# A change to a kernel

A Trainium2 kernel in raw Bass. Each change is traced through the code before it is run; then its result is given, and at the end why.

## The inputs

From the reference program:

~~~python
kernel_name = 'mk_adaln_d1_jaxref_r4_08cac4'
~~~

The reference program's inputs, by name, type and shape:

~~~text
L0_attn_X: float32 [2, 2048, 512]
L0_attn_S_n: float32 [2, 512]
L0_attn_W_Q: float32 [512, 512]
L0_attn_hh_b: float32 [512]
L0_attn_gn_weight: float32 [512]
L0_attn_gn_bias: float32 [512]
L0_ffn_lut: float32 [16]
L0_ffn_gate_idx: int32 [1376, 512]
L0_ffn_up_idx: int32 [1376, 512]
L0_ffn_down_idx: int32 [512, 1376]
L0_c: float32 [2, 512]
L0_wmod: float32 [512, 3072]
~~~

## The kernel

This version passes the check below. Parts that the changes do not touch are left out, as marked.

~~~python
from contextlib import ExitStack, contextmanager
import numpy as np
import concourse.bass as bass
from concourse import mybir
F32 = mybir.dt.float32
F16 = mybir.dt.float16
I32 = mybir.dt.int32
ALU = mybir.AluOpType
ACT = mybir.ActivationFunctionType
AX = mybir.AxisListType.X
RMAX = bass.bass_isa.ReduceOp.max
P = 128
BATCH, T, C = 2, 2048, 512
BLK = 512
A = BLK // P
K = C // P
NB = T // BLK
F = 1376
J = -(-F // P)
F_LAST = F - (J - 1) * P
GRP, GSZ = 32, 16
ROPE = 64
S = 2
G = BATCH * NB // S
LUT = 16
EPS = 1e-5
RSQRT_SEED = float(0x5F3759DF)
EXP1 = float(1 << 23)
SA, CA, GA, SB, CB, GB = range(6)
NCH = 3 * J
AHEAD = 4
SUMMED = AHEAD * NB + 6
POOL_PAIRS = 2
V, HALF = LUT // 2, P // 2
SPLIT = ((0, 0), (0, 1), (1, 0))
class Steps:
    def __init__(self, eng, sem):
        self.eng, self.sem, self.base, self.n = eng, sem, 0, 0
    def mark(self, ins):
        ins.then_inc(self.sem, 1)
        self.n += 1
    def wait(self):
        self.eng.wait_ge(self.sem, self.base + self.n)
    def step(self, ins):
        self.mark(ins)
        self.wait()
    @contextmanager
    def loop(self, first, end, per):
        start = self.base + self.n
        with self.eng.Fori(first, end) as i:
            self.base, self.n = start + (i - first) * per, 0
            yield i
            assert self.n == per, self.n
        self.base, self.n = start + (end - first) * per, 0
def reach(eng, sem, value):
    if not isinstance(value, int) or value > 0:
        eng.wait_ge(sem, value)
def build(nc, x, wq, hh_b, gn_w, gn_b, lut, idx, c_t, wmod, cos, sin, out):
    x2_dram = nc.dram_tensor("x2_dram", (BATCH, NB, P, A * C), F32, kind="Internal").ap()
# ... lines 60 to 62 left out
    with ExitStack() as ctx:
        def sb(name, shape, dt):
            return ctx.enter_context(nc.sbuf_tensor(name, shape, dt))
        def sem(name):
            return ctx.enter_context(nc.semaphore(name))
        w_all = sb("w_all", [P, 2 * NCH * BLK], F16)
        W = [w_all[:, h * NCH * BLK:(h + 1) * NCH * BLK] for h in range(2)]
        MOD_AT = (0, 8, NCH, 16, NCH + 16, NCH + 24)
        DIAG_AT = 24
        mod_w = [w_all[:, at * BLK:at * BLK + 2 * K * C].bitcast(F32).rearrange("p (k n) -> p k n", k=K)
                 for at in MOD_AT]
        diag = w_all[:, DIAG_AT * BLK:DIAG_AT * BLK + V * P].rearrange("p (v n) -> p v n", v=V)
        hid = [sb(f"hid{h}", [P, J * S * BLK], F16) for h in range(2)]
        h2 = [sb(f"h2_{h}", [P, S, K, BLK], F16) for h in range(2)]
        work = sb("work", [P, 2 * A * C], F32)
        H = work[:, 0:A * C].rearrange("p (a n) -> p a n", a=A)
        hq_all = work[:, A * C:2 * A * C].bitcast(F16)
        hq = [hq_all[:, h * K * BLK:(h + 1) * K * BLK].rearrange("p (k n) -> p k n", k=K) for h in range(2)]
        R = [sb(f"R{i}", [P, A * C], F32) for i in range(2)]
# ... lines 82 to 84 left out
        WQ = [sb(f"WQ{h}", [P, K, C], F16) for h in range(2)]
        cosT = sb("cosT", [P, T // P * (ROPE // 2)], F32)
        sinT = sb("sinT", [P, T // P * (ROPE // 2)], F32)
        hhS = sb("hhS", [P, C], F32)
        gaB = sb("gaB", [P, BATCH, C], F32)
        gbB = sb("gbB", [P, BATCH, C], F32)
        sg = sb("sg", [P, S, BLK], F32)
        ident = sb("ident", [P, P], F32)
        vec = sb("vec", [P, 5, K, BATCH], F32)
        gnw = sb("gnw", [P, K], F32)
        gnb = sb("gnb", [P, K], F32)
        cT = sb("cT", [P, K, BATCH], F32)
        lutS = sb("lutS", [P, LUT], F32)
        lutH = sb("lutH", [P, 2, LUT], F32)
        lut16 = sb("lut16", [P, LUT], F16)
        lutQ = sb("lutQ", [P, 2, LUT // 2], F32)
        esel = sb("esel", [P, P // 2], F32)
        shift = sb("shift", [P, 1], F32)
# ... lines 103 to 105 left out
        ls = sb("ls", [P, 5, A], F32)
        gs = sb("gs", [P, 4, A * GRP], F32)
        col = sb("col", [P, 16], F32)
        hd = sb("hd", [P, S, BLK], F32)
        ps = ctx.enter_context(nc.psum_tensor("ps", [P, 8 * BLK], F32))
        def bank(i):
            return ps[:, i * BLK:(i + 1) * BLK]
        GU, TB, QY = (0, 1, 2, 3), (4, 5), (6, 7)
        def part(t, i):
            return t[:, i * BLK:(i + 1) * BLK]
        onehot = [hid[i][:, 0:LUT * BLK].rearrange("p (v h n) -> p v h n", v=V, h=2) for i in range(2)]
        idx_sum = [hid[i][:, LUT * BLK:(LUT + 4) * BLK].bitcast(I32).rearrange("p (h n) -> p h n", h=2)
                   for i in range(2)]
        idx16 = [hid[i][:, (LUT + 4) * BLK:(LUT + 6) * BLK].rearrange("p (h n) -> p h n", h=2) for i in range(2)]
        h2_f32 = h2[0].rearrange("p s k n -> p (s k n)").bitcast(F32)
        bias_rows = [[part(h2_f32, i) for i in range(2)],
                     [hid[i][:, (J - 1) * S * BLK:].bitcast(F32) for i in range(2)]]
        idx_sel = [h32[:, i].bitcast(I32) for i in range(2)]
        bit = [sq[:, i].bitcast(I32) for i in range(2)]
        mask = [xa[:, i].bitcast(I32) for i in range(3)]
        pairs = [[part(work, g) for g in range(8)], [part(R[g // 4], g % 4) for g in range(8)]]
        (c_wqmax, c_wqall, c_sq, c_isq, c_s, c_is, c_sh, c_kappa, c_kappa2, c_e, c_tmp) = \
            (col[:, i:i + 1] for i in range(11))
        def idx_loaded(w, par):
            if isinstance(w, int) and w < SUMMED:
                return 16 * (w - par) + 32
            return 8 * (w - par) + 16 + 8 * SUMMED
        x_in = sem("x_in"); x_in_h = sem("x_in_h"); rows_in = [sem("rows_in0"), sem("rows_in1")]
        wq_in = sem("wq_in"); const_in = sem("const_in"); rope_in = sem("rope_in")
        mod_in = [sem(f"mod_in{s}") for s in range(6)]
        idx_in = [sem("idx_in0"), sem("idx_in1")]
        x2_out = sem("x2_out"); x2_rest = sem("x2_rest"); y_out = [sem("y_out0"), sem("y_out1")]
        id_zero = sem("id_zero"); id_ready = sem("id_ready"); wq_all = sem("wq_all")
        dstep = sem("dstep")
        silu_c = sem("silu_c"); vec_mm = sem("vec_mm"); row_mm = sem("row_mm")
        vec_ready = sem("vec_ready"); row_ready = sem("row_ready")
        wq_max = sem("wq_max"); wq_ready = sem("wq_ready")
        ln_stats = sem("ln_stats"); xn_ready = sem("xn_ready"); xt_ready = sem("xt_ready")
        h32_ready = sem("h32_ready"); hi_ready = sem("hi_ready"); lo_ready = sem("lo_ready")
        q_ready = sem("q_ready"); q_taken = sem("q_taken"); pre_tanh = sem("pre_tanh"); tanh_ready = sem("tanh_ready")
        centered = sem("centered"); squared = sem("squared"); sq_summed = sem("sq_summed")
        g_ready = sem("g_ready"); gt_ready = sem("gt_ready"); x2_ready = sem("x2_ready")
# ... lines 148 to 157 left out
        SELECT_AFTER = [u * 7 // 4 for u in range(NCH - SUMMED)]
        LN_A = [0, 1, 2, 3, 8, 9, 10, 11]
        LN_B = [4, 5, 6, 7, 12, 13, 14, 15]
        R_A = [0, 1, 2, 3, 6, 7, 8, 9]
        R_D = [4, 5, 10, 11, 12, 13, 14, 15]
        @block.sync
        def _(sp):
            def load_x(src, m, tile=xa):
                reach(sp, xt_ready, K * m if tile is xa else 0)
                sp.dma_start(tile[:], src).then_inc(x_in if tile is xa else x_in_h, 16)
            def load_idx(w, par):
                if isinstance(w, int) and w < SUMMED:
                    reach(sp, idx16_ready, w - 1)
                    for d in range(2):
                        sp.dma_start(idx_sum[par][d * HALF:(d + 1) * HALF],
                                     idx[w].rearrange("(h p) n -> p h n", h=2)).then_inc(idx_in[par], 16)
                else:
                    reach(sp, idx_used, w - 1 - SUMMED)
                    sp.dma_start(idx_sel[par], idx[w] if isinstance(w, int) else
                                 idx[bass.ds(w, 1)].squeeze(0)).then_inc(idx_in[par], 16)
            def load_rows(r, src):
                sp.dma_start(R[r].rearrange("p (q n) -> p q n", q=A), src).then_inc(rows_in[r], 16)
            def rows_of_block(b, q):
                return x.rearrange("b (m p q) n -> b q p m n", p=P, q=A)[b, q]
            def x2_of_block(b, q):
                return x2_dram.rearrange("b m p (q n) -> b q p m n", q=A)[b, q]
            sp.dma_start(cT[:], c_t).then_inc(const_in, 16)
            sp.dma_start(lutS[:], lut.partition_broadcast(P)).then_inc(const_in, 16)
            sp.dma_start(hhS[:], hh_b.partition_broadcast(P)).then_inc(const_in, 16)
# ... lines 187 to 190 left out
            def load_mod(s):
                sp.dma_start(mod_w[s], mod_v[s]).then_inc(mod_in[s], 16)
            load_mod(SA)
            sp.dma_start(wq_f32, wq.rearrange("(k p) n -> p k n", p=P)).then_inc(wq_in, 16)
# ... lines 195 to 236 left out
            def load_ffn_block(blk):
                load_x(x2_rows[blk // NB, blk % NB], LN_B[blk])
            def out_rows_of(g, s, first):
                blk = g * S + s
                with sp.Fori(first, first + A // 2) as q:
                    sp.wait_ge(o_ready, blk * A + q + 1)
                    sp.dma_start(out_rows[blk // NB, blk % NB, :, bass.ds(q, 1), :].squeeze(1),
                                 R[R_D[blk] % 2][:, bass.ds(q * C, C)]).then_inc(y_out[R_D[blk] % 2], 16)
            def down_io(g):
                for s in range(S):
                    out_rows_of(g, s, 0)
                    if g + 1 < G and s == 0:
                        load_ffn_block((g + 1) * S + 1)
                    if g == 0 and s == 1:
                        load_x(x_toks[1, 0], LN_A[NB])
                    if g == 1 and s == 1:
                        load_ffn_block(3 * S)
                    out_rows_of(g, s, A // 2)
            def load_down_rows(g, s):
                blk = g * S + s
                if g >= 2:
                    sp.wait_ge(y_out[R_D[blk] % 2], 16 * A * (blk // 2))
                load_rows(R_D[blk] % 2, x2_rows[blk // NB, blk % NB])
            for g in range(G):
# ... lines 261 to 263 left out
                if g == 1:
                    for q in range(NB):
# ... lines 266 to 276 left out
                        sp.dma_start(x2_of_block(1, q), R[R_A[n] % 2].rearrange("p (q n) -> p q n", q=A)) \
                          .then_inc(x2_out, 16)
                    sp.wait_ge(x2_out, 16 * BATCH * NB)
                    load_ffn_block(2 * S)
                for s in range(S):
                    load_down_rows(g, s)
                down_io(g)
            for r in range(2):
                sp.wait_ge(y_out[r], 16 * A * BATCH * NB // 2)
        @block.gpsimd
        def _(pool):
            nc.gpsimd.memset(ident[:], 0.0).then_inc(id_zero, 1)
            pool.wait_ge(id_zero, 1)
            nc.gpsimd.affine_select(out=ident[:], in_=ident[:], compare_op=ALU.not_equal, fill=1.0, base=0,
                                    pattern=[[-1, P]], channel_multiplier=1).then_inc(id_ready, 1)
            pool.wait_ge(id_ready, 1)
            nc.gpsimd.tensor_tensor(esel[:], ident[:, 0:HALF], ident[:, HALF:P], ALU.add).then_inc(esel_ready, 1)
            pool.wait_ge(esel_ready, 1)
            pool.wait_ge(lut_split, 1)
# ... lines 296 to 302 left out
            def split_lo(m, hi, lo):
                for k in range(K):
                    pool.wait_ge(hi_ready, K * m + k + 1)
                    nc.gpsimd.tensor_tensor(lo[:, k], h32[:, k % 2], hi[:, k], ALU.subtract).then_inc(lo_ready, 1)
            def half_idx(w, par):
                reach(pool, onehot_ready, w - 1)
                pool.wait_ge(idx_in[par], idx_loaded(w, par))
                nc.gpsimd.tensor_scalar(idx16[par], idx_sum[par], shift[:], None, ALU.add).then_inc(idx16_ready, 1)
            def some_pairs(w, par):
                pool.wait_ge(bit_ready, w - SUMMED + 1)
                pool.wait_ge(w_built, w - 1)
                for g in range(POOL_PAIRS):
                    ins = nc.gpsimd.tensor_scalar(pairs[par][g], bit[par], lutD[:, g:g + 1],
                                                  lutS[:, 2 * g:2 * g + 1], ALU.mult, ALU.add)
                ins.then_inc(pool_pairs, 1)
            def table_lo(w, par):
                pool.wait_ge(w_hi, w - SUMMED + 1)
                hi, lo = (W[h][:, bass.ds(w * BLK, BLK)] for h in range(2))
                nc.gpsimd.tensor_tensor(lo, pairs[par][0], hi, ALU.subtract).then_inc(w_built, 1)
            def add_bias_rows(n, b):
                r = R_A[n] % 2
                pool.wait_ge(rows_in[r], 16 * (R_A[n] // 2 + 1))
                for k in range(K):
                    Rk, bias = R[r][:, k * C:(k + 1) * C], bias_rows[b][k % 2]
                    reach(pool, rows_added, K * n + k - 1)
                    nc.gpsimd.tensor_scalar(bias, gaB[:, b], gnb[:, k:k + 1], None, ALU.mult).then_inc(rows_bias, 1)
                    pool.wait_ge(rows_bias, K * n + k + 1)
                    nc.gpsimd.tensor_tensor(Rk, Rk, bias, ALU.add).then_inc(rows_added, 1)
# ... lines 331 to 373 left out
        def _(act):
            def norm(m, x_=xa):
                act.wait_ge(ln_stats, m + 1)
                for a in range(A):
                    ins = nc.scalar.activation(x_[:, a], x_[:, a], ACT.Identity,
                                               bias=ls[:, 3, a:a + 1], scale=ls[:, 2, a:a + 1])
                ins.then_inc(xn_ready, 1)
            def affine(m, scale, shift, b, dest, dest_free, banks=TB, halves=(0, 1)):
                for k2 in (2 * h for h in halves):
                    for k in (k2, k2 + 1):
                        act.wait_ge(xt_ready, K * m + k + 1)
                        reach(act, lo_ready, K * m + max(k - 1, 0))
                        nc.scalar.activation(h32[:, k % 2], bank(banks[k % len(banks)]), ACT.Identity,
                                             bias=vec[:, shift, k, b:b + 1], scale=vec[:, scale, k, b:b + 1]) \
                          .then_inc(h32_ready, 1)
                    for k in (k2, k2 + 1):
                        act.wait_ge(h32_ready, K * m + k + 1)
                        if k == 0:
                            dest_free()
                        nc.scalar.activation(dest[:, k], h32[:, k % 2], ACT.Copy).then_inc(hi_ready, 1)
            def tanh(n, a):
                act.wait_ge(pre_tanh, A * n + a + 1)
                nc.scalar.activation(H[:, a], H[:, a], ACT.Tanh, scale=c_isq).then_inc(tanh_ready, 1)
            def square(n, a):
                act.wait_ge(centered, A * n + a + 1)
                reach(act, sq_summed, A * n + max(a - 1, 0))
                nc.scalar.activation(sq[:, a % 2], H[:, a], ACT.Square).then_inc(squared, 1)
            def silu(g, j, s):
                u = (g * J + j) * S + s
                act.wait_ge(gu_ready, u + 1)
                reach(act, hd_ready, u - 1)
                nc.scalar.activation(sg[:, s], bank(GU[2 * s]), ACT.Silu, scale=c_is).then_inc(silu_ready, 1)
            def hid_hi(g, j, s):
                u = (g * J + j) * S + s
                act.wait_ge(hd_ready, u + 1)
                nc.scalar.activation(hid[0][:, bass.ds((j * S + s) * BLK, BLK)], hd[:, s], ACT.Copy) \
                  .then_inc(hid_hi_ready, 1)
            def summed_out(w, par):
                act.wait_ge(w_sum, w + 1)
                for half in range(2):
                    rows = slice(half * HALF, (half + 1) * HALF)
                    for h in range(2):
                        ins = nc.scalar.activation(W[h][rows, bass.ds(w * BLK, BLK)],
                                                   bank(GU[2 * par + half])[h * HALF:(h + 1) * HALF], ACT.Copy)
                ins.then_inc(w_built, 1)
            def pair_tables(w, par):
                act.wait_ge(bit_ready, w - SUMMED + 1)
                act.wait_ge(w_built, w - 1)
                for g in range(POOL_PAIRS, 8):
                    ins = nc.scalar.activation(pairs[par][g], bit[par], ACT.Identity,
                                               bias=lutS[:, 2 * g:2 * g + 1], scale=lutD[:, g:g + 1])
                ins.then_inc(pairs_ready, 1)
            act.wait_ge(const_in, 80)
            nc.scalar.activation(cT[:], cT[:], ACT.Silu).then_inc(silu_c, 1)
            norm(0)
            act.wait_ge(vec_ready, 1)
            affine(0, CA, SA, 0, hq[0], lambda: None)
            def attn_block(q, last):
                w = AHEAD * q
                tanh(q, 0); tanh(q, 1); square(q, 0); tanh(q, 2); square(q, 1)
                if not last:
                    norm(q + 1)
                tanh(q, 3)
                summed_out(w, 0)
                square(q, 2); square(q, 3)
                summed_out(w + 1, 1)
                if not last:
                    affine(q + 1, CA, SA, 0, hq[0], lambda: act.wait_ge(q_ready, A * q + A))
                summed_out(w + 2, 0)
                summed_out(w + 3, 1)
            with act.Fori(0, NB - 1) as q:
                attn_block(q, False)
            attn_block(NB - 1, True)
            w = AHEAD * NB
            summed_out(w, 0)
            summed_out(w + 1, 1)
            act.wait_ge(vec_ready, 2)
            summed_out(w + 2, 0)
            norm(LN_B[0])
            affine(LN_B[0], CB, SB, 0, h2[0][:, 0], lambda: None)
            norm(LN_B[1], H)
            for h in range(2):
                affine(LN_B[1], CB, SB, 0, h2[0][:, 1], lambda: None, halves=(h,))
                summed_out(w + 3 + h, 1 - h)
            summed_out(w + 5, 1)
# ... lines 459 to 468 left out
            def gate_units(g, first, end):
                with act.Fori(first, end) as j:
                    for s in range(S):
                        silu(g, j, s)
                        hid_hi(g, j, s)
            for g in range(G):
                if g == 1:
# ... lines 476 to 479 left out
                    def attn_unit_silu(q, i):
                        silu(g, 2 + 2 * q + i // S, i % S)
                    def attn_unit_hi(q, i):
                        hid_hi(g, 2 + 2 * q + i // S, i % S)
                    def attn_block(q, last):
                        n, m = NB + q, LN_A[NB] + q
                        tanh(n, 0); tanh(n, 1); square(n, 0); tanh(n, 2); square(n, 1)
                        if not last:
                            norm(m + 1)
                        tanh(n, 3)
                        attn_unit_silu(q, 0)
                        square(n, 2)
                        attn_unit_silu(q, 1)
                        for h in range(2):
                            if not last:
                                affine(m + 1, CA, SA, 1, hq[0], lambda: act.wait_ge(q_ready, A * n + A), halves=(h,))
                            if h == 0:
                                square(n, 3)
                        attn_unit_hi(q, 0); attn_unit_hi(q, 1)
                        for i in range(2, 2 * S):
                            attn_unit_silu(q, i); attn_unit_hi(q, i)
# ... lines 501 to 512 left out
        def _(dve):
# ... lines 514 to 516 left out
            def alone():
                v.memset(col[:, 15:16], 0.0)
# ... lines 519 to 532 left out
            def stats(m, x_=xa):
                if x_ is xa:
                    late = not isinstance(m, int) or m > LN_B[1]
                    dve.wait_ge(x_in, 16 * m + (0 if late else 16))
                else:
                    dve.wait_ge(x_in_h, 16)
                for a in range(A):
                    ins = v.bn_stats(st[:, a], x_[:, a])
                step(ins)
                alone()
                for a in range(A):
                    ins = v.bn_aggr(mv[:, a], st[:, a])
                step(ins)
                reach(dve, xn_ready, m)
                step(v.tensor_scalar(ls[:, 0], mv[:, :, 1], EPS, None, ALU.add))
                rsqrt(ls[:, 0], ls[:, 1], ls[:, 2])
                v.scalar_tensor_tensor(ls[:, 3], mv[:, :, 0], -1.0, ls[:, 2], ALU.mult, ALU.mult) \
                 .then_inc(ln_stats, 1)
            def rope_relu(n, q, a):
                reach(dve, pre_tanh, A * n + a)
                dve.wait_ge(q_ready, A * n + a + 1)
                Q = bank(QY[a % 2])
# ... lines 555 to 565 left out
                v.scalar_tensor_tensor(H[:, a, ROPE:], Q[:, ROPE:], 0.0, hhS[:, ROPE:], ALU.max, ALU.add) \
                 .then_inc(q_taken, 1)
                v.scalar_tensor_tensor(H[:, a, 0:ROPE], gs2[:, 0:ROPE], 0.0, hhS[:, 0:ROPE],
                                       ALU.max, ALU.add).then_inc(pre_tanh, 1)
            def center(n, a):
                dve.wait_ge(tanh_ready, A * n + a + 1)
                Hg = H[:, a].rearrange("p (g e) -> p g e", e=GSZ)
                sums = gs[:, 0, a * GRP:(a + 1) * GRP]
                step(v.tensor_reduce(sums, Hg, axis=AX, op=ALU.add))
                v.scalar_tensor_tensor(Hg, sums.unsqueeze(2).broadcast_to((P, GRP, GSZ)), -1.0 / GSZ, Hg,
                                       ALU.mult, ALU.add) \
                 .then_inc(centered, 1)
            def sum_squares(n, a):
                dve.wait_ge(squared, A * n + a + 1)
                v.tensor_reduce(gs[:, 1, a * GRP:(a + 1) * GRP], sq[:, a % 2].rearrange("p (g e) -> p g e", e=GSZ),
                                axis=AX, op=ALU.add).then_inc(sq_summed, 1)
            def group_scale(n, b, masks_par=None):
                dve.wait_ge(sq_summed, A * n + A)
                step(v.tensor_scalar(gs[:, 1], gs[:, 1], 1.0 / GSZ, EPS, ALU.mult, ALU.add))
                rsqrt(gs[:, 1], gs[:, 2], gs[:, 3], masks_par)
                r = gs[:, 3].rearrange("p (a g) -> p a g", a=A)
                ga = vec[:, GA, :, b].unsqueeze(2).broadcast_to((P, A, GRP))
                step(v.tensor_tensor(r, r, ga, ALU.mult))
                Hg = H.rearrange("p a (g e) -> p (a g) e", e=GSZ)
                v.tensor_tensor(Hg, Hg, gs[:, 3].unsqueeze(2).broadcast_to((P, A * GRP, GSZ)), ALU.mult) \
                 .then_inc(g_ready, 1)
            def residual(n, r):
                dve.wait_ge(rows_added, K * (n + 1))
                for k in range(K):
                    Rk = R[r][:, k * C:(k + 1) * C]
                    dve.wait_ge(gt_ready, K * n + k + 1)
                    v.scalar_tensor_tensor(Rk, bank(TB[k % 2]), gnw[:, k:k + 1], Rk, ALU.mult, ALU.add) \
                     .then_inc(x2_ready, 1)
            def masks(w, par):
                masks_free(w)
                for v_ in range(V):
                    entry_mask(par, v_)
            def masks_free(w):
                reach(dve, w_sum, w - 1)
                dve.wait_ge(idx16_ready, w + 1)
            def entry_mask(par, v_):
                ins = v.tensor_scalar(onehot[par][:, v_], idx16[par], float(v_), None, ALU.is_equal)
                if v_ == V - 1:
                    ins.then_inc(onehot_ready, 1)
            def low_bit(w, par):
                dve.wait_ge(idx_in[par], idx_loaded(w, par))
                v.tensor_scalar(bit[par], idx_sel[par], 1, None, ALU.bitwise_and).then_inc(bit_ready, 1)
            def build_chunk(w, par, more=True):
                for i in range(3):
                    ins = v.tensor_scalar(mask[i], idx_sel[par], 2 << i, None, ALU.bitwise_and)
# ... lines 616 to 628 left out
            def hidden(g, j, s):
                u = (g * J + j) * S + s
                reach(dve, hid_ready, u - 1)
                dve.wait_ge(silu_ready, u + 1)
                v.scalar_tensor_tensor(hd[:, s], bank(GU[2 * s + 1]), c_kappa, sg[:, s], ALU.mult, ALU.mult) \
                 .then_inc(hd_ready, 1)
            def hid_lo(g, j, s):
                u = (g * J + j) * S + s
                dve.wait_ge(hid_hi_ready, u + 1)
                at = bass.ds((j * S + s) * BLK, BLK)
                v.tensor_tensor(hid[1][:, at], hd[:, s], hid[0][:, at], ALU.subtract).then_inc(hid_ready, 1)
            def down_out(g, s, q, b, par):
                d = (g * S + s) * A + q
                r = R_D[g * S + s] % 2
                dve.wait_ge(y_ready, d + 1)
                step(v.scalar_tensor_tensor(hd[:, par], bank(QY[par]), c_kappa2, gbB[:, b], ALU.mult, ALU.mult))
                Rq = R[r][:, bass.ds(q * C, C)]
                v.tensor_tensor(Rq, hd[:, par], Rq, ALU.add).then_inc(o_ready, 1)
            dve.wait_ge(const_in, 80)
            gs2 = gs[:, 2]
            def magnitude(dst, src):
                step(v.tensor_scalar(dst.bitcast(I32), src.bitcast(I32), 0x7FFFFFFF, None, ALU.bitwise_and))
            def exponent(dst, src, lowest, highest):
                step(v.tensor_scalar(dst.bitcast(I32), src.bitcast(I32), 0x7F800000, None, ALU.bitwise_and))
                step(v.tensor_scalar(dst.bitcast(I32), dst.bitcast(I32), lowest * EXP1, highest * EXP1,
                                     ALU.max, ALU.min))
            def field(dst, src, times, plus):
                step(v.tensor_scalar(dst.bitcast(I32), src.bitcast(I32), float(times), plus * EXP1,
                                     ALU.mult, ALU.add))
# ... lines 658 to 687 left out
            v.tensor_scalar(hhS[:], hhS[:], c_sq, None, ALU.mult)
            step(v.tensor_scalar(wq_s, wq_f32, c_sq, None, ALU.mult))
            step(v.tensor_scalar(WQ[0].rearrange("p k n -> p (k n)"), wq_s, 1.0, None, ALU.mult))
            v.tensor_tensor(WQ[1].rearrange("p k n -> p (k n)"), wq_s, WQ[0].rearrange("p k n -> p (k n)"),
                            ALU.subtract).then_inc(wq_ready, 1)
            vps = bank(QY[1])[:, 0:5 * K * BATCH].rearrange("p (s k b) -> p s k b", s=5, k=K)
            gate_ps = bank(GU[3])[:, 0:5 * K * BATCH].rearrange("p (s k b) -> p s k b", s=5, k=K)
            def gate_of(dst, src, tmp, tmp2):
                v.tensor_scalar(tmp, src, 0.0, 2.0, ALU.is_ge, ALU.mult)
                magnitude(tmp2, src)
                step(v.tensor_scalar(tmp2, tmp2, 0.25, None, ALU.max))
                return v.scalar_tensor_tensor(dst, tmp, 1.0, tmp2, ALU.subtract, ALU.mult)
            dve.wait_ge(vec_mm, 1)
            v.tensor_copy(vec[:, SA], vps[:, SA])
            v.tensor_scalar(vec[:, CA], vps[:, CA], 1.0, None, ALU.add).then_inc(vec_ready, 1)
            dve.wait_ge(rope_in, 32)
            def gates_of_attn():
                dve.wait_ge(vec_mm, 2)
                flat = lambda t: t.rearrange("p k b -> p (k b)")
                step(gate_of(flat(vec[:, GA]), flat(gate_ps[:, GA]), gs[:, 3, 0:K * BATCH],
                             gs[:, 3, K * BATCH:2 * K * BATCH]))
                for b in range(BATCH):
                    dve.wait_ge(row_mm, b + 1)
                    step(gate_of(gaB[:, b], bank(GU[b]), hd[:, 0], hd[:, 1]))
                    ins = v.memset(col[:, 14:15], 0.0)
                ins.then_inc(row_ready, 1)
            masks(0, 0)
            gates_of_attn()
            def scales_of_ffn():
                dve.wait_ge(vec_mm, 3)
                v.tensor_copy(vec[:, SB], vps[:, SB])
                v.tensor_scalar(vec[:, CB], vps[:, CB], 1.0, None, ALU.add).then_inc(vec_ready, 1)
            def attn_block(q, half, last):
                w = AHEAD * q
                masks(w + 1, 1)
                rope_relu(q, q, 0); rope_relu(q, q, 1); center(q, 0); rope_relu(q, q, 2); center(q, 1)
                if not last:
                    stats(q + 1)
                rope_relu(q, q, 3)
                sum_squares(q, 0); center(q, 2); sum_squares(q, 1); center(q, 3)
                if not last:
                    masks(w + 2, 0)
                sum_squares(q, 2); sum_squares(q, 3)
                if last:
                    group_scale(q, 0)
                    masks(w + 2, 0)
                else:
                    masks_free(w + 3)
                    group_scale(q, 0, 1)
                    masks(w + 4, 0)
                if q == NB - 2:
                    scales_of_ffn()
                residual(q, half)
                if last:
                    masks(w + 3, 1)
                    masks(w + 4, 0)
            for q in range(NB):
                attn_block(q, q % 2, q == NB - 1)
            w = AHEAD * NB
            masks(w + 1, 1)
            masks(w + 2, 0)
            stats(LN_B[0])
            masks(w + 3, 1)
            stats(LN_B[1], H)
            masks(w + 4, 0)
            masks(w + 5, 1)
            for b in range(BATCH):
                dve.wait_ge(row_mm, BATCH + b + 1)
                step(gate_of(gbB[:, b], bank(QY[b]), hd[:, 0], hd[:, 1]))
            low_bit(SUMMED, SUMMED % 2)
            w = SUMMED
            for u in range(S * J):
                hidden(0, u // S, u % S)
                if u in SELECT_AFTER:
                    build_chunk(w, w % 2, w + 1 < NCH)
# ... lines 763 to 767 left out
            def gate_units(g, first, end):
                with steps.loop(first, end, 0) as j:
                    for s in range(S):
                        hidden(g, j, s)
                        hid_lo(g, j, s)
            for g in range(G):
                b = g * S // NB
                if g == 1:
                    stats(LN_A[NB])
                    gate_units(g, 0, 2)
                    def attn_hidden(q, i):
                        hidden(g, 2 + 2 * q + i // S, i % S)
                    def attn_lo(q, i):
                        hid_lo(g, 2 + 2 * q + i // S, i % S)
                    def attn_block(q, half, last):
                        n, m = NB + q, LN_A[NB] + q
                        rope_relu(n, q, 0); rope_relu(n, q, 1); center(n, 0); rope_relu(n, q, 2); center(n, 1)
                        if not last:
                            stats(m + 1)
                        rope_relu(n, q, 3)
                        sum_squares(n, 0); center(n, 2); sum_squares(n, 1); center(n, 3)
                        attn_hidden(q, 0)
                        sum_squares(n, 2); sum_squares(n, 3)
                        attn_hidden(q, 1)
                        group_scale(n, 1)
                        attn_lo(q, 0); attn_lo(q, 1)
                        attn_hidden(q, 2); attn_lo(q, 2)
                        residual(n, half)
                        attn_hidden(q, 3); attn_lo(q, 3)
# ... lines 797 to 811 left out
        def _(pe):
            def transpose_x(m, a_blocks, x_=xa, banks=TB):
                pe.wait_ge(xn_ready, m + 1)
                for k in range(K):
                    if k == 0:
                        reach(pe, h32_ready, K * m)
                        reach(pe, x2_ready, K * a_blocks)
                    if k >= len(banks):
                        pe.wait_ge(h32_ready, K * m + k - 1)
                    for a in range(A):
                        ins = nc.tensor.transpose(bank(banks[k % len(banks)])[:, a * P:(a + 1) * P],
                                                  x_[:, a, k * P:(k + 1) * P], ident[:])
                    ins.then_inc(xt_ready, 1)
            def project(n, m, y_before):
                pe.wait_ge(lo_ready, K * (m + 1))
                reach(pe, o_ready, y_before)
                for a in range(A):
                    reach(pe, q_taken, A * n + max(a - 1, 0))
                    for k in range(K):
                        for i, (wp, hp) in enumerate(SPLIT):
                            ins = nc.tensor.matmul(bank(QY[a % 2]), hq[hp][:, k, a * P:(a + 1) * P], WQ[wp][:, k],
                                                   start=(k == 0 and i == 0), stop=(k == K - 1 and i == 2))
                    ins.then_inc(q_ready, 1)
            def transpose_g(n, m):
                pe.wait_ge(g_ready, n + 1)
                pe.wait_ge(h32_ready, K * (m + 1))
                for k in range(K):
                    if k >= 2:
                        pe.wait_ge(x2_ready, K * n + k - 1)
                    for a in range(A):
                        ins = nc.tensor.transpose(bank(TB[k % 2])[:, a * P:(a + 1) * P],
                                                  H[:, a, k * P:(k + 1) * P], ident[:])
                    ins.then_inc(gt_ready, 1)
            def sum_chunk(w, par, first=False):
                pe.wait_ge(onehot_ready, w + 1)
                reach(pe, w_built, w if first else w - 1)
                for half in range(2):
                    for v_ in range(V):
                        ins = nc.tensor.matmul(bank(GU[2 * par + half]), diag[:, v_], onehot[par][:, v_, half],
                                               start=v_ == 0, stop=v_ == V - 1)
                ins.then_inc(w_sum, 1)
            def gate_up(g, j, s):
                u = (g * J + j) * S + s
                reach(pe, hd_ready, u - 1)
                for t in range(2):
                    for k in range(K):
                        for i, (wp, hp) in enumerate(SPLIT):
                            at = (2 * j + t) * BLK + k * P
                            ins = nc.tensor.matmul(bank(GU[2 * s + t]), W[wp][:, bass.ds(at, P)], h2[hp][:, s, k],
                                                   start=(k == 0 and i == 0), stop=(k == K - 1 and i == 2))
                ins.then_inc(gu_ready, 1)
            def down(g, s, q, par, first=False):
                d = (g * S + s) * A + q
                reach(pe, o_ready, d - 1 if g or s or par else d)
                for j in range(J):
                    if first and j == J - 1:
                        pe.wait_ge(hid_ready, (g + 1) * J * S - S + s + 1)
                    for i, (wp, hp) in enumerate(SPLIT):
                        at = (j * S + s) * BLK + q * P
                        w_at = (2 * J + j) * BLK
                        ins = nc.tensor.matmul(bank(QY[par]), hid[hp][:, bass.ds(at, P)], W[wp][:, w_at:w_at + BLK],
                                               start=(j == 0 and i == 0), stop=(j == J - 1 and i == 2))
                ins.then_inc(y_ready, 1)
            def mod_vec(sections, to=QY[1]):
                if sections[0] == SB:
                    pe.wait_ge(q_taken, A * (NB - 1))
                for s in sections:
                    pe.wait_ge(mod_in[s], 16)
                    for kb in range(K):
                        at = (s * K + kb) * BATCH
                        for k in range(K):
                            ins = nc.tensor.matmul(bank(to)[:, at:at + BATCH], mod_w[s][:, k, kb * P:(kb + 1) * P],
                                                   cT[:, k], start=k == 0, stop=k == K - 1)
                ins.then_inc(vec_mm, 1)
            def mod_row(s, banks):
                if banks is QY:
                    pe.wait_ge(q_taken, A * NB)
                pe.wait_ge(mod_in[s], 16)
                for b in range(BATCH):
                    for k in range(K):
                        ins = nc.tensor.matmul(bank(banks[b]), cT[:, k, b:b + 1].broadcast_to((P, P)),
                                               mod_w[s][:, k], start=k == 0, stop=k == K - 1)
                    ins.then_inc(row_mm, 1)
            pe.wait_ge(silu_c, 1)
            pe.wait_ge(id_ready, 1)
            mod_vec((SA, CA))
            mod_vec((GA,), GU[3])
            transpose_x(0, 0)
            mod_row(GA, GU)
            pe.wait_ge(wq_ready, 1)
            pe.wait_ge(diag_ready, 1)
            def attn_block(q, last=False, scales=False):
                w = AHEAD * q
                project(q, q, 0)
                sum_chunk(w, 0, True)
                sum_chunk(w + 1, 1)
                if last:
                    mod_row(GB, QY)
                    transpose_g(q, q)
                else:
                    transpose_x(q + 1, q)
                sum_chunk(w + 2, 0)
                if scales:
                    mod_vec((SB, CB))
                sum_chunk(w + 3, 1)
                if not last:
                    transpose_g(q, q + 1)
            pe.wait_ge(row_ready, 1)
            with pe.Fori(0, NB - 2) as q:
                attn_block(q)
            attn_block(NB - 2, scales=True)
            pe.wait_ge(vec_ready, 2)
            attn_block(NB - 1, last=True)
            w = AHEAD * NB
            for i in range(3):
                sum_chunk(w + i, i % 2)
            transpose_x(LN_B[0], NB)
            sum_chunk(w + 3, 1)
            transpose_x(LN_B[1], NB, H)
            sum_chunk(w + 4, 0)
            sum_chunk(w + 5, 1)
            pe.wait_ge(w_built, SUMMED)
            for g in range(G):
                if g == 0:
                    for s in range(S):
                        pe.wait_ge(lo_ready, K * (LN_B[s] + 1))
                        gate_up(g, 0, s)
                    with pe.Fori(1, J) as j:
                        pe.wait_ge(w_built, 2 * j + 2)
                        for s in range(S):
# ... lines 942 to 945 left out
                if g == 1:
# ... lines 947 to 950 left out
                    gate_up(g, 1, 1)
                    def attn_block(q, last):
                        n, m = NB + q, LN_A[NB] + q
                        project(n, m, A * S * g)
                        gate_up(g, 2 + 2 * q, 0)
                        gate_up(g, 2 + 2 * q, 1)
                        if not last:
                            transpose_x(m + 1, n)
                        gate_up(g, 3 + 2 * q, 0)
                        gate_up(g, 3 + 2 * q, 1)
                        transpose_g(n, m if last else m + 1)
# ... lines 962 to 979 left out
_INS = {"x": "L0_attn_X", "wq": "L0_attn_W_Q", "hh_b": "L0_attn_hh_b", "lut": "L0_ffn_lut", "wmod": "L0_wmod"}
def chunks(gate_idx, up_idx, down_idx):
    def padded(a):
        return np.concatenate([a, np.zeros((J * P - F,) + a.shape[1:], a.dtype)])
    def by_channel(a):
        return padded(a).reshape(J, P, K, P).transpose(0, 3, 2, 1)
    down = padded(np.ascontiguousarray(down_idx.T)).reshape(J, P, K * P)
    gate_up = np.stack([by_channel(gate_idx), by_channel(up_idx)], axis=1).reshape(2 * J, P, BLK)
    return np.concatenate([gate_up, down])
def rope_tables():
    e = (np.arange(0, ROPE, 2, dtype=np.float32) / np.float32(ROPE)).astype(np.float64)
    inv_freq = (1 / (np.float64(10000) ** e).astype(np.float32)).astype(np.float32)
    angle = np.arange(T, dtype=np.float32)[:, None] * inv_freq[None, :]
    lay = lambda a: np.ascontiguousarray(
        a.astype(np.float32).reshape(T // P, P, ROPE // 2).transpose(1, 0, 2).reshape(P, -1))
    return lay(np.cos(angle.astype(np.float64))), lay(np.sin(angle.astype(np.float64)))
def kernel(**inputs):
    import concourse.bacc as bacc
    from concourse.bass_utils import run_bass_kernel_spmd as run
    nc = bacc.Bacc("TRN2", target_bir_lowering=False, num_devices=1)
    a = {k: np.ascontiguousarray(inputs[v]) for k, v in _INS.items()}
    by_part = lambda v: np.ascontiguousarray(np.asarray(v).reshape(-1, P).T)
    a["gn_w"], a["gn_b"] = by_part(inputs["L0_attn_gn_weight"]), by_part(inputs["L0_attn_gn_bias"])
    a["c_t"] = np.ascontiguousarray(np.asarray(inputs["L0_c"]).reshape(BATCH, K, P).transpose(2, 1, 0))
    a["idx"] = chunks(*(np.asarray(inputs[f"L0_ffn_{n}_idx"]) for n in ("gate", "up", "down")))
    a["cos"], a["sin"] = rope_tables()
    aps = {k: nc.dram_tensor(f"{k}_dram", v.shape, mybir.dt.from_np(v.dtype), kind="ExternalInput").ap()
           for k, v in a.items()}
    out = nc.dram_tensor("out_dram", (BATCH, T, C), F32, kind="ExternalOutput").ap()
    build(nc, **aps, out=out)
# ... lines 1010 to 1012 left out
~~~

## The check

Each version is built for the chip and then run in the instruction-level simulator with its race detector on. The run must end, and the outputs must be finite and agree with the reference within bounds. A version can fail by a data race, a semaphore race, a deadlock, NaN or inf, wrong values, a read of memory that it has not written, or a refusal by the build. The simulator fills memory that was never written with NaN and refuses most reads of bytes that still belong to an earlier tile. The race detector takes semaphore waits and drains, with what follows from them, as order. Queue order serves between TensorE's matmuls and transposes, except in the row-tile case below; on another engine it does not order a compute instruction's write after an earlier compute instruction's read, whatever the distance. It also counts as data races, when nothing orders them, two engines on one PSUM bank and 32-partition quadrant, reads included; two matmuls from different row tiles of one tiling mode into one bank and quadrant; and two Pool instructions in which different Q7 cores both read or both write the same 16 partitions, the cores being counted from each operand's start partition. A wait on an engine's compute instruction covers its earlier compute instructions. Most reads of SBUF or PSUM bytes last written under another tensor's name are refused, padding included.

## Change 1, to the kernel above

~~~diff
--- before.py
+++ after.py
@@ -93,7 +93,6 @@
         vec = sb("vec", [P, 5, K, BATCH], F32)
         gnw = sb("gnw", [P, K], F32)
         gnb = sb("gnb", [P, K], F32)
-        cT = sb("cT", [P, K, BATCH], F32)
         lutS = sb("lutS", [P, LUT], F32)
         lutH = sb("lutH", [P, 2, LUT], F32)
         lut16 = sb("lut16", [P, LUT], F16)
@@ -113,6 +112,9 @@
         GU, TB, QY = (0, 1, 2, 3), (4, 5), (6, 7)
         def part(t, i):
             return t[:, i * BLK:(i + 1) * BLK]
+        mod_rows = [part(h2[1].rearrange("p s k n -> p (s k n)").bitcast(F32), i) for i in range(2)]
+        cT = part(h2[1].rearrange("p s k n -> p (s k n)").bitcast(F32), 2)[:, 0:K * 32] \
+            .rearrange("p (k n) -> p k n", k=K)
         onehot = [hid[i][:, 0:LUT * BLK].rearrange("p (v h n) -> p v h n", v=V, h=2) for i in range(2)]
         idx_sum = [hid[i][:, LUT * BLK:(LUT + 4) * BLK].bitcast(I32).rearrange("p (h n) -> p h n", h=2)
                    for i in range(2)]
@@ -137,6 +139,7 @@
         x2_out = sem("x2_out"); x2_rest = sem("x2_rest"); y_out = [sem("y_out0"), sem("y_out1")]
         id_zero = sem("id_zero"); id_ready = sem("id_ready"); wq_all = sem("wq_all")
         dstep = sem("dstep")
+        mod_mm = sem("mod_mm"); mod_copied = sem("mod_copied"); gate_made = sem("gate_made")
         silu_c = sem("silu_c"); vec_mm = sem("vec_mm"); row_mm = sem("row_mm")
         vec_ready = sem("vec_ready"); row_ready = sem("row_ready")
         wq_max = sem("wq_max"); wq_ready = sem("wq_ready")
@@ -425,7 +428,12 @@
                 ins.then_inc(pairs_ready, 1)
             act.wait_ge(const_in, 80)
             nc.scalar.activation(cT[:], cT[:], ACT.Silu).then_inc(silu_c, 1)
+            def copy_mod(n, rows, group):
+                act.wait_ge(mod_mm, n + 1)
+                nc.scalar.activation(mod_rows[group][rows], bank(QY[1])[rows], ACT.Copy).then_inc(mod_copied, 1)
+            copy_mod(0, slice(0, 64), 0)
             norm(0)
+            copy_mod(1, slice(64, 96), 0)
             act.wait_ge(vec_ready, 1)
             affine(0, CA, SA, 0, hq[0], lambda: None)
             def attn_block(q, last):
@@ -445,6 +453,7 @@
                 attn_block(q, False)
             attn_block(NB - 1, True)
             w = AHEAD * NB
+            copy_mod(2, slice(0, 96), 1)
             summed_out(w, 0)
             summed_out(w + 1, 1)
             act.wait_ge(vec_ready, 2)
@@ -691,7 +700,6 @@
             v.tensor_tensor(WQ[1].rearrange("p k n -> p (k n)"), wq_s, WQ[0].rearrange("p k n -> p (k n)"),
                             ALU.subtract).then_inc(wq_ready, 1)
             vps = bank(QY[1])[:, 0:5 * K * BATCH].rearrange("p (s k b) -> p s k b", s=5, k=K)
-            gate_ps = bank(GU[3])[:, 0:5 * K * BATCH].rearrange("p (s k b) -> p s k b", s=5, k=K)
             def gate_of(dst, src, tmp, tmp2):
                 v.tensor_scalar(tmp, src, 0.0, 2.0, ALU.is_ge, ALU.mult)
                 magnitude(tmp2, src)
@@ -701,16 +709,19 @@
             v.tensor_copy(vec[:, SA], vps[:, SA])
             v.tensor_scalar(vec[:, CA], vps[:, CA], 1.0, None, ALU.add).then_inc(vec_ready, 1)
             dve.wait_ge(rope_in, 32)
+            def gate_rows(n, group):
+                rows = slice(64, 96)
+                dve.wait_ge(mod_copied, n + 1)
+                m = mod_rows[group][rows]
+                gate_of(m, m, hd[rows, 0], hd[rows, 1]).then_inc(gate_made, 1)
             def gates_of_attn():
                 dve.wait_ge(vec_mm, 2)
-                flat = lambda t: t.rearrange("p k b -> p (k b)")
-                step(gate_of(flat(vec[:, GA]), flat(gate_ps[:, GA]), gs[:, 3, 0:K * BATCH],
-                             gs[:, 3, K * BATCH:2 * K * BATCH]))
+                v.tensor_copy(vec[:, GA], vps[:, GA])
                 for b in range(BATCH):
                     dve.wait_ge(row_mm, b + 1)
-                    step(gate_of(gaB[:, b], bank(GU[b]), hd[:, 0], hd[:, 1]))
-                    ins = v.memset(col[:, 14:15], 0.0)
+                    ins = v.tensor_copy(gaB[:, b], bank(GU[b]))
                 ins.then_inc(row_ready, 1)
+            gate_rows(1, 0)
             masks(0, 0)
             gates_of_attn()
             def scales_of_ffn():
@@ -735,8 +746,6 @@
                     masks_free(w + 3)
                     group_scale(q, 0, 1)
                     masks(w + 4, 0)
-                if q == NB - 2:
-                    scales_of_ffn()
                 residual(q, half)
                 if last:
                     masks(w + 3, 1)
@@ -744,7 +753,9 @@
             for q in range(NB):
                 attn_block(q, q % 2, q == NB - 1)
             w = AHEAD * NB
+            scales_of_ffn()
             masks(w + 1, 1)
+            gate_rows(2, 1)
             masks(w + 2, 0)
             stats(LN_B[0])
             masks(w + 3, 1)
@@ -753,7 +764,8 @@
             masks(w + 5, 1)
             for b in range(BATCH):
                 dve.wait_ge(row_mm, BATCH + b + 1)
-                step(gate_of(gbB[:, b], bank(QY[b]), hd[:, 0], hd[:, 1]))
+                ins = v.tensor_copy(gbB[:, b], bank(QY[b]))
+            step(ins)
             low_bit(SUMMED, SUMMED % 2)
             w = SUMMED
             for u in range(S * J):
@@ -872,59 +884,71 @@
                         ins = nc.tensor.matmul(bank(QY[par]), hid[hp][:, bass.ds(at, P)], W[wp][:, w_at:w_at + BLK],
                                                start=(j == 0 and i == 0), stop=(j == J - 1 and i == 2))
                 ins.then_inc(y_ready, 1)
-            def mod_vec(sections, to=QY[1]):
-                if sections[0] == SB:
-                    pe.wait_ge(q_taken, A * (NB - 1))
+            def mod_product(sections):
                 for s in sections:
+                    i = s % 3
                     pe.wait_ge(mod_in[s], 16)
+                    for k in range(K):
+                        ins = nc.tensor.matmul(bank(QY[1])[32 * i:32 * (i + 1)],
+                                               cT[:, k],
+                                               mod_w[s][:, k], start=k == 0, stop=k == K - 1)
+                ins.then_inc(mod_mm, 1)
+            def mod_vec(n, sections):
+                pe.wait_ge(mod_copied, n + 1)
+                for s in sections:
+                    i, group = s % 3, s // 3
+                    rows = slice(32 * i, 32 * i + BATCH)
                     for kb in range(K):
                         at = (s * K + kb) * BATCH
-                        for k in range(K):
-                            ins = nc.tensor.matmul(bank(to)[:, at:at + BATCH], mod_w[s][:, k, kb * P:(kb + 1) * P],
-                                                   cT[:, k], start=k == 0, stop=k == K - 1)
+                        ins = nc.tensor.transpose(bank(QY[1])[:, at:at + BATCH],
+                                                  mod_rows[group][rows, kb * P:(kb + 1) * P], ident[rows, rows])
                 ins.then_inc(vec_mm, 1)
             def mod_row(s, banks):
-                if banks is QY:
-                    pe.wait_ge(q_taken, A * NB)
-                pe.wait_ge(mod_in[s], 16)
+                i, group = s % 3, s // 3
+                pe.wait_ge(gate_made, group + 1)
+                rows = slice(32 * i, 32 * i + BATCH)
                 for b in range(BATCH):
-                    for k in range(K):
-                        ins = nc.tensor.matmul(bank(banks[b]), cT[:, k, b:b + 1].broadcast_to((P, P)),
-                                               mod_w[s][:, k], start=k == 0, stop=k == K - 1)
-                    ins.then_inc(row_mm, 1)
+                    one = ident[rows, 32 * i + b:32 * i + b + 1].broadcast_to((BATCH, P))
+                    nc.tensor.matmul(bank(banks[b]), one, mod_rows[group][rows], start=True, stop=True) \
+                      .then_inc(row_mm, 1)
             pe.wait_ge(silu_c, 1)
             pe.wait_ge(id_ready, 1)
-            mod_vec((SA, CA))
-            mod_vec((GA,), GU[3])
+            mod_product((SA, CA))
+            mod_vec(0, (SA, CA))
+            pe.wait_ge(vec_ready, 1)
+            mod_product((GA,))
             transpose_x(0, 0)
+            pe.wait_ge(gate_made, 1)
+            mod_vec(1, (GA,))
             mod_row(GA, GU)
             pe.wait_ge(wq_ready, 1)
             pe.wait_ge(diag_ready, 1)
-            def attn_block(q, last=False, scales=False):
+            def attn_block(q, last=False):
                 w = AHEAD * q
                 project(q, q, 0)
                 sum_chunk(w, 0, True)
                 sum_chunk(w + 1, 1)
                 if last:
-                    mod_row(GB, QY)
+                    pe.wait_ge(q_taken, A * NB)
+                    mod_product((SB, CB, GB))
                     transpose_g(q, q)
                 else:
                     transpose_x(q + 1, q)
                 sum_chunk(w + 2, 0)
-                if scales:
-                    mod_vec((SB, CB))
+                if last:
+                    mod_vec(2, (SB, CB))
                 sum_chunk(w + 3, 1)
                 if not last:
                     transpose_g(q, q + 1)
             pe.wait_ge(row_ready, 1)
-            with pe.Fori(0, NB - 2) as q:
+            with pe.Fori(0, NB - 1) as q:
                 attn_block(q)
-            attn_block(NB - 2, scales=True)
-            pe.wait_ge(vec_ready, 2)
             attn_block(NB - 1, last=True)
             w = AHEAD * NB
             for i in range(3):
                 sum_chunk(w + i, i % 2)
+            pe.wait_ge(vec_ready, 2)
+            mod_row(GB, QY)
             transpose_x(LN_B[0], NB)
             sum_chunk(w + 3, 1)
             transpose_x(LN_B[1], NB, H)
@@ -1000,7 +1024,7 @@
     a = {k: np.ascontiguousarray(inputs[v]) for k, v in _INS.items()}
     by_part = lambda v: np.ascontiguousarray(np.asarray(v).reshape(-1, P).T)
     a["gn_w"], a["gn_b"] = by_part(inputs["L0_attn_gn_weight"]), by_part(inputs["L0_attn_gn_bias"])
-    a["c_t"] = np.ascontiguousarray(np.asarray(inputs["L0_c"]).reshape(BATCH, K, P).transpose(2, 1, 0))
+    a["c_t"] = np.tile(np.asarray(inputs["L0_c"]).reshape(BATCH, K, P).transpose(2, 1, 0), (1, 1, 32 // BATCH))
     a["idx"] = chunks(*(np.asarray(inputs[f"L0_ffn_{n}_idx"]) for n in ("gate", "up", "down")))
     a["cos"], a["sin"] = rope_tables()
     aps = {k: nc.dram_tensor(f"{k}_dram", v.shape, mybir.dt.from_np(v.dtype), kind="ExternalInput").ap()
~~~

### Trace

1. The diff, in order.
 - `cT` loses its own tensor. It becomes 128 fp32 columns of part 2 of `h2[1]`, shape [P, 4, 32]; `mod_rows[0]`, `mod_rows[1]` become parts 0 and 1.
 - New semaphores: `mod_mm`, `mod_copied`, `gate_made`.
 - ACT gains `copy_mod` 0, 1 and 2, reading bank `QY[1]` = 7.
 - DVE drops `gate_ps`, gains `gate_rows`, copies gates from PSUM, and moves `scales_of_ffn` behind the attention loop.
 - PE replaces the old `mod_vec` and `mod_row` by `mod_product` (matmul to 32 partitions), transposes, and one-hot row broadcasts.
 - The host tiles `c_t` to 32 columns.

2. Shapes. `np.tile(..., (1, 1, 32 // BATCH))` gives [128, 4, 32], matching `cT`, with column j holding batch j % 2. `mod_product` takes `cT[:, k]` [128, 32] and `mod_w[s][:, k]` [128, 512], so the output is [32, 512] at partitions 32i. For i = 0, 1, 2 these start at 0, 32, 64, which are legal column tiles. Each first matmul has `start=k == 0`, and by the Trainium skill's PSUM page that clears only the quadrants written, so sections do not harm each other.

3. Do the new tenants of `h2[1]` clash with its real use? `split_lo` for LN 4 writes `h2[1][:, 0]`, which is parts 0 and 1; LN 5 writes parts 2 and 3. The Pool write waits for `hi_ready`, which follows `xt_ready` of `transpose_x(LN_B[0], NB)`. On PE that stands after `mod_row(GB, QY)`, the last reader, and a wait on a PE instruction covers its earlier ones. This order closes it; the Pool calls of `split_lo`, and where `wq_f32` and `wq_s` live, are left out.

4. First use, PE against ACT. `mod_product((SA, CA))` raises `mod_mm` to 1; `copy_mod(0, slice(0, 64), 0)` waits for 1 and raises `mod_copied` to 1; `mod_vec(0, ...)` waits for 1. The ACT read of bank 7 is therefore over before PE writes there again. DVE's read waits for `vec_mm` 1, and PE's next product waits for `vec_ready` 1. Cross-engine order holds.

5. Now the transposes inside `mod_vec(0, (SA, CA))`. For s = 0 the input is `mod_rows[0][0:2, ...]` with `ident[0:2, 0:2]`: contraction of two rows from partition 0. For s = 1 the input is `mod_rows[0][32:34, ...]` with `ident[32:34, 32:34]`: two rows from partition 32. The Trainium skill's TensorE page takes the row position from where the operands start in SBUF, so these sit in row groups 0 and 32. Each is a small contraction with 128 output partitions, so both have the same tile shape.

6. Where do they write? Both use `bank(QY[1])[:, at:at + BATCH]`. For s = 0, `at` is 0, 2, 4, 6; for s = 1 it is 8, 10, 12, 14. The columns are disjoint, yet the bank is 7 and the partitions are 0 to 127, hence all four quadrants in both cases. Does something order the kb = 3 transpose of SA and the kb = 0 transpose of CA? The loop has one wait, `pe.wait_ge(mod_copied, n + 1)`, ahead of both, and one increment, `ins.then_inc(vec_mm, 1)`, after both. Nothing stands between. The PSUM page says different row tiles may not access one bank at the same time and leaves the synchronization to software; the check does not let queue order serve across row tiles. Disjoint columns do not help, since the rule goes by bank and quadrant. This is a data race at the start of the program.

7. The GA path. `gate_rows(1, 0)` waits `mod_copied` 2, alters rows 64 to 95, and raises `gate_made` to 1; `mod_vec(1, (GA,))` and `mod_row(GA, GU)` use only row group 64, so no second row tile appears inside them. `gate_of` orders its scratch through the `step` calls. ACT does `norm(0)`, then `copy_mod(1)`, whose `mod_mm` 2 needs `vec_ready` 1 and the load behind `mod_in[GA]`, so no cycle arises at this point.

8. The last attention block, q = 3, w = 12. PE runs `sum_chunk(12)`, `sum_chunk(13)`, `mod_product((SB, CB, GB))` (`mod_mm` = 3), `transpose_g(3, 3)`, `sum_chunk(14)`, then `mod_vec(2, (SB, CB))`, which waits for `mod_copied` 3, and only then `sum_chunk(15)`.

9. Who brings `mod_copied` to 3? `copy_mod(2, slice(0, 96), 1)` on ACT, placed after `attn_block(NB - 1, True)`. That block ends in `summed_out(w + 3, 1)`, here chunk 15, with `act.wait_ge(w_sum, w + 1)` at 16. `w_sum` stands at 15 after chunk 14, and the sixteenth increment is `sum_chunk(15)`, behind PE's wait. ACT waits for PE and PE for ACT: a certain hang, much later than step 6.

10. Remaining places. The mod weights survive the later product: SB and CB lie in chunks 16 to 23 of the two halves, GB in 24 to 31 of half 1, and up to that product only chunks through 13 can have been written. The `mod_row` operand `ident[rows, ...].broadcast_to((2, 128))` starts at partition 64, as does its moving operand. `mod_vec(2, ...)` repeats the row-tile fault with sections 3 and 4, though the hang stops PE before it.

11. Weighing. Two faults stand on every schedule: the unordered transposes from row tiles 0 and 32 into bank 7, executed in the first instructions of PE, and the cycle between `mod_vec(2)` and `copy_mod(2)` in the last attention block. The row-tile conflict is met first, with the race detector on during the run. The forecast is a data race; the hang is the runner-up, should the detector not count these transposes as one tiling mode.

Verdict before the run: it fails with a data race (chance of passing: 3 in 100).

### Result

The version failed with a data race.

~~~text
PsumBankConflict: PSUM bank conflict (core 0): PE WRITE(ps) and the earlier PE WRITE(ps) both use PSUM bank 7, partitions 0-31, and nothing orders them: the earlier instruction is PE instruction #12 and engine PE is only synchronized with PE instructions through #8. PSUM collision: two Tensor Engine matmuls from different row tiles (stationary operands at SBUF partitions 0 and 32, tiling mode 32x128) write the same PSUM bank quadrant (partitions 0-127 and 0-127) without ordering. The PE array runs different row tiles of one tiling mode concurrently; on trn2 this is NRT error 1004 (PSUM_COLLISION) at 4 or more fp32 columns per matmul and silently wrong sums at 1-2 columns.
Prior Instruction I-4656 :  PE Matmult out=[dt.float32@ps_set+3590:[[4096, 128], [1, 2]]] in=[dt.float32@ident_set:[[128, 2], [1, 2]], dt.float32@h2_1_set+384:[[2048, 2], [1, 128]]] start_tensor_calc=True stop_tensor_calc=True is_transpose=True tile_size=(32, 128) tile_position=(0, 0) 
Current Instruction I-4657 :  PE Matmult out=[dt.float32@ps_set+3592:[[4096, 128], [1, 2]]] in=[dt.float32@ident_set+4128:[[128, 2], [1, 2]], dt.float32@h2_1_set+65536:[[2048, 2], [1, 128]]] start_tensor_calc=True stop_tensor_calc=True is_transpose=True tile_size=(32, 128) tile_position=(32, 0) 
~~~

## Trying a fix

Step 6 found it: PE #12 (I-4656, SA's last transpose, row tile 0) and I-4657 (CA's first, row tile 32) meet in bank 7 unordered. Sections need a completion wait between them; `mod_vec(2, (SB, CB))` shares the slip. Step 9's hang needs `sum_chunk(w + 3, 1)` first.

~~~diff
--- before.py
+++ after.py
@@ -141,4 +141,5 @@
         dstep = sem("dstep")
         mod_mm = sem("mod_mm"); mod_copied = sem("mod_copied"); gate_made = sem("gate_made")
+        mod_turned = sem("mod_turned")
         silu_c = sem("silu_c"); vec_mm = sem("vec_mm"); row_mm = sem("row_mm")
         vec_ready = sem("vec_ready"); row_ready = sem("row_ready")
@@ -898,4 +899,7 @@
                 for s in sections:
                     i, group = s % 3, s // 3
+                    if s != sections[0]:
+                        ins.then_inc(mod_turned, 1)
+                        pe.wait_ge(mod_turned, group + 1)
                     rows = slice(32 * i, 32 * i + BATCH)
                     for kb in range(K):
@@ -936,8 +940,8 @@
                     transpose_x(q + 1, q)
                 sum_chunk(w + 2, 0)
+                sum_chunk(w + 3, 1)
                 if last:
                     mod_vec(2, (SB, CB))
-                sum_chunk(w + 3, 1)
-                if not last:
+                else:
                     transpose_g(q, q + 1)
             pe.wait_ge(row_ready, 1)
~~~

PE now waits for the first section's last transpose before the second row tile starts; `mod_turned` reaches 1 for group 0 and 2 for group 1. `sum_chunk(15)` lets ACT finish `summed_out(15)` and run `copy_mod(2)`, so `mod_vec(2)` and then `scales_of_ffn` proceed. The added semaphore is a small risk. The larger one is a left-out line: another tenant of `h2[1]`, or a wait tied to the old order. A pass is likelier than not. Chance of passing: 77 in 100.

The patched version passed the check.

The pass confirms that both `mod_vec` calls over two sections run with the new wait and that the program ends; the patched version was not run on a chip. The patch cures the row-tile fault. It makes CA's transposes wait for SA's and CB's for SB's, and moves SB's and CB's behind `sum_chunk(w + 3, 1)`. No run met the hang or tested that move alone. No further printed place shows the fault.

## Why change 1 failed

The deciding rule stands in the Trainium skill's PSUM page: different row tiles may not access one bank at the same time, and software must order them. Before the change, the matmuls of `mod_vec` and `mod_row` contracted over all 128 partitions, so no second row tile existed and queue order served.

A chip is likely harmed too: for two TensorE writes from different row tiles the page gives error 1004 at four or more columns and silently wrong sums at 1-2, and these transposes have two. Whether transposes give the same symptom is not run.

The trace in hindsight. Step 6 decided it; step 5 supplied the row tiles.

The hang of steps 8 and 9 was never run: the race stopped the failing version first, and the patched version no longer has the cycle. The printed lines support it.

The result settles step 11's doubt whether the transposes count as one tiling mode: they do. Step 3 left the place of `wq_f32` and `wq_s` open; the patched version's pass shows no clash there under the check.

To carry over. When small matmuls or transposes take operands from different 32-partition starts, check that those of one tiling mode that share an output bank and quadrant use one row tile, or that a semaphore wait or a drain orders the later one after the earlier one's completion; disjoint columns and TensorE queue order are not enough.
